# A change to a kernel

A Trainium2 kernel in Tile. Each change is traced through the code before it is run; then its result is given, and at the end why.

## The inputs

From the reference program:

~~~python
kernel_name = 'mk_recurrent_d4_jaxref_r8_51d1ce'
~~~

The reference program's inputs, by name, type and shape:

~~~text
L0_attn_x: float32 [16, 256, 128]
L0_attn_mask: bool [256, 256]
L0_attn_Wq: float32 [128, 128]
L0_attn_Wk: float32 [128, 128]
L0_attn_Wv: float32 [128, 128]
L0_attn_Wout: float32 [128, 128]
L0_ffn_Win: float32 [128, 64]
L0_ffn_bin_: float32 [64]
L0_ffn_W1: float32 [64, 16]
L0_ffn_b1: float32 [64, 16]
L0_ffn_W2: float32 [64, 16]
L0_ffn_b2: float32 [64]
L0_ffn_Wout: float32 [64, 128]
L0_ffn_bout: float32 [128]
L1_attn_W_q: float32 [128, 128]
L1_attn_b_q: float32 [128]
L1_attn_W_k: float32 [128, 128]
L1_attn_b_k: float32 [128]
L1_attn_W_v: float32 [128, 128]
L1_attn_b_v: float32 [128]
L1_attn_W_o: float32 [128, 128]
L1_attn_b_o: float32 [128]
L1_ffn_Ws: float32 [8, 128]
L1_ffn_bs: float32 [8]
L1_ffn_W1: float32 [8, 128, 128]
L1_ffn_b1: float32 [8, 128]
L1_ffn_W2: float32 [8, 128, 128]
L1_ffn_b2: float32 [8, 128]
L2_attn_ln_g: float32 [128]
L2_attn_ln_b: float32 [128]
L2_attn_W_in: float32 [128, 512]
L2_attn_conv_w: float32 [256, 1, 4]
L2_attn_conv_b: float32 [256]
L2_attn_W_xp: float32 [256, 40]
L2_attn_W_dt: float32 [8, 256]
L2_attn_dt_bias: float32 [256]
L2_attn_A_log: float32 [256, 16]
L2_attn_D_skip: float32 [256]
L2_attn_W_out: float32 [256, 128]
L2_ffn_Wr: float32 [128, 16]
L2_ffn_br: float32 [16]
L2_ffn_W1: float32 [16, 128, 512]
L2_ffn_b1: float32 [16, 512]
L2_ffn_W2: float32 [16, 512, 128]
L2_ffn_b2: float32 [16, 128]
L3_attn_Wq: float32 [128, 128]
L3_attn_bq: float32 [128]
L3_attn_Wk: float32 [128, 128]
L3_attn_bk: float32 [128]
L3_attn_Wv: float32 [128, 128]
L3_attn_bv: float32 [128]
L3_attn_Wg: float32 [128, 1]
L3_attn_bg: float32 [1]
L3_ffn_wqkv: float32 [2, 128, 1536]
L3_ffn_q_scale: float32 [2, 64]
L3_ffn_k_scale: float32 [2, 64]
L3_ffn_wo: float32 [2, 512, 128]
L3_ffn_ln_g: float32 [2, 128]
L3_ffn_ln_b: float32 [2, 128]
L3_ffn_w1: float32 [2, 128, 682]
L3_ffn_b1: float32 [2, 682]
L3_ffn_w2: float32 [2, 341, 128]
L3_ffn_b2: float32 [2, 128]
~~~

## The kernel

This version passes the check below. Parts that the changes do not touch are left out, as marked.

~~~python
import math
from contextlib import ExitStack
import numpy as np
import concourse.bass as bass
import concourse.tile as tile
from concourse import mybir
from concourse._compat import with_exitstack
F32 = mybir.dt.float32
I32 = mybir.dt.int32
BF16 = mybir.dt.bfloat16
AF = mybir.ActivationFunctionType
ALU = mybir.AluOpType
AX = mybir.AxisListType
PSUM = bass.MemoryType.PSUM
DRAM = bass.MemoryType.DRAM
P = 128
B = 16
S = 256
D = 128
NT = B * S // P
# ... lines 21 to 25 left out
def constants():
# ... lines 27 to 47 left out
    for name, t in (("cos", np.cos(freq)), ("sin", np.sin(freq))):
        first = -t if name == "sin" else t
# ... lines 50 to 60 left out
class Net:
    def __init__(self, tc, ctx, a):
        self.tc, self.nc, self.a, self.ctx = tc, tc.nc, a, ctx
# ... lines 64 to 69 left out
        self.ident = self.const("ident")
# ... lines 71 to 73 left out
        self.desc, self.before = self.const("desc"), self.const("before")
        self.mhalf = self.keep.tile([P, 32], F32, name="mhalf")
        nc.vector.memset(self.mhalf, -0.5)
    def load(self, pool, ap, name, shape=None, eng=None):
# ... lines 78 to 89 left out
        return self.load(pool, ap.partition_broadcast(P), name, shape=[P, n])
# ... lines 91 to 109 left out
    def apart(self, group, ins):
        ins = ins.ins if hasattr(ins, "ins") else ins
        self.tc.add_to_no_dep_group(group, ins)
        self.tc.declare_no_dep(ins, group=group, reason="different rows")
# ... lines 114 to 128 left out
    def norm_rows(self, pool, outs, ins, name):
        nc, n = self.nc, len(ins)
        mv = pool.tile([P, n, 2], F32, name=name + "_mv")
        for j, t in enumerate(ins):
            st = pool.tile([P, 6], F32, name=name + "_st")
# ... lines 134 to 141 left out
    def layernorm(self, again=False):
        with self.tc.tile_pool(name="ln", bufs=3) as pool, self.tc.tile_pool(
# ... lines 144 to 147 left out
    def norm_tiles(self, pool, ps, c, name, again=False):
        nc = self.nc
        tiles = range(4 * c, 4 * c + 4)
# ... lines 151 to 165 left out
        g = pool.tile([P, n, D], F32, name="gate")
# ... lines 167 to 169 left out
    def attn8(self, w, bias=None, wout=None, penalty=None):
        nc, tc = self.nc, self.tc
        scale = 1.0 / math.sqrt(8.0)
        LAG = 14
        H = 16 * B
        with ExitStack() as ctx:
            cp = ctx.enter_context(tc.tile_pool(name="at_c", bufs=1))
            pool = ctx.enter_context(tc.tile_pool(name="at", bufs=2))
            small = ctx.enter_context(tc.tile_pool(name="at_s", bufs=2))
            ep = ctx.enter_context(tc.tile_pool(name="at_e", bufs=22))
            dram = ctx.enter_context(tc.tile_pool(name="at_d", bufs=2, space=DRAM))
            psa = ctx.enter_context(tc.tile_pool(name="at_pa", bufs=3, space=PSUM))
# ... lines 182 to 187 left out
            if bias is not None:
                add = [self.column(cp, bias[n], n + "add") for n in "qk"]
# ... lines 190 to 210 left out
            def project(p, j):
                pq = psm.tile([P, 2 * S], F32, name="pm")
                nc.tensor.matmul(
                    pq, wqk[j], self.xnT[:, 2 * p * S : 2 * (p + 1) * S], start=True, stop=True
                )
                c = pool.tile([P, 2 * S], F32, name="qk")
                if bias is None:
                    nc.scalar.copy(c, pq)
                else:
                    nc.scalar.activation(c, pq, AF.Identity, bias=add[j])
                d = dram.tile([P, 2 * S], F32, name="qkd")
                nc.sync.dma_start(d, c)
                heads = d.rearrange("(g j e) s -> j e g s", g=4, j=4)
                for i in range(2):
                    out = (qbuf, kbuf)[j][(2 * p + i) % 4]
                    for r in range(4):
                        nc.sync.dma_start(
                            out[32 * r : 32 * r + 8], heads[r][:, :, i * S : (i + 1) * S]
                        )
# ... lines 230 to 246 left out
            def scores(n, m):
                pa = psa.tile([P, 2, S], F32, name="pa") if n is not None else None
# ... lines 249 to 276 left out
                if m is not None:
                    e = ep.tile([P, 2, S], F32, name="e")
                    nc.scalar.activation(e, pb, AF.Exp, scale=scale)
                    if penalty is not None:
                        eng = nc.vector if m % 16 in (2, 5, 9, 12, 15) else nc.gpsimd
# ... lines 282 to 296 left out
            def weigh(i):
                b, half = divmod(i, 2)
                po = psm.tile([P, 2, S], F32, name="pm")
                for g in range(2):
                    for k in range(2):
                        for j in range(4):
                            nc.tensor.matmul(
                                po[32 * j : 32 * j + 32, g, :],
                                vbuf[b % 3][:, k, 8 * half + 4 * g + j, :],
                                es[8 * i + 4 * g + j][:, k, :],
                                start=(k == 0),
                                stop=(k == 1),
                                tile_position=(0, 32 * j),
                            )
                for j in range(8):
                    del es[8 * i + j]
                oT = small.tile([P, 2, S], F32, name="oT")
                nc.scalar.copy(oT, po)
                pos[i] = oT
            def turn(i):
# ... lines 317 to 332 left out
                pf = pt.rearrange("p q g h e -> p (q g h) e")
# ... lines 334 to 359 left out
            parts = {}
# ... lines 361 to 402 left out
    def ffn0(self):
        nc, tc, a = self.nc, self.tc, self.a
        with ExitStack() as ctx:
# ... lines 406 to 408 left out
            psa = ctx.enter_context(tc.tile_pool(name="f0_pa", bufs=2, space=PSUM))
# ... lines 410 to 425 left out
            w1, b1, w2 = (halves(a["L0_ffn_" + n], n) for n in ("W1", "b1", "W2"))
# ... lines 427 to 430 left out
            b2 = self.load(cp, a["L0_ffn_b2"].rearrange("(p o) -> p o", o=1), "b2")
            b2w = cp.tile([64, P], F32, name="b2w")
            nc.vector.tensor_copy(b2w, b2.to_broadcast([64, P]))
            pb = psa.tile([P, 512], F32, name="pa")
# ... lines 435 to 439 left out
                pa = psa.tile([P, 512], F32, name="pa")
# ... lines 441 to 469 left out
    def attn1(self):
        nc, tc, a = self.nc, self.tc, self.a
        with ExitStack() as ctx:
            cp = ctx.enter_context(tc.tile_pool(name="a1_c", bufs=1))
            pool = ctx.enter_context(tc.tile_pool(name="a1", bufs=3))
            psa = ctx.enter_context(tc.tile_pool(name="a1_pa", bufs=3, space=PSUM))
            psb = ctx.enter_context(tc.tile_pool(name="a1_pb", bufs=3, space=PSUM))
            wT = cp.tile([P, 4, D], F32, name="wT")
            pt = psa.tile([P, 4, D], F32, name="pa")
# ... lines 479 to 494 left out
                pq = psa.tile([P, S], F32, name="pa")
# ... lines 496 to 499 left out
                pkv = psa.tile([P, 2, 2, D], F32, name="pa")
# ... lines 501 to 535 left out
                pz = psa.tile([P, S], F32, name="pa")
# ... lines 537 to 546 left out
    def first_max(self, pool, v, n_e, name):
# ... lines 548 to 550 left out
        wide = lambda t: t.rearrange("p (t o) -> p t o", o=1).to_broadcast([P, NT, n_e])
# ... lines 552 to 561 left out
        pl = ps.tile([P, NT, n_e], F32, name="tot")
# ... lines 563 to 570 left out
    def softmax_terms(self, pool, l, mx, n_e):
        nc = self.nc
        e = pool.tile([P, NT, n_e], F32, name="sm_e")
        wide = mx.rearrange("p (t o) -> p t o", o=1).to_broadcast([P, NT, n_e])
# ... lines 575 to 580 left out
    def ranks(self, pool, ps, ohs, n_e, name):
# ... lines 582 to 586 left out
        for k, oh in enumerate(ohs):
# ... lines 588 to 593 left out
            tot = ps.tile([P, NT, n_e], F32, name="tot")
# ... lines 595 to 611 left out
    def ffn1(self, ydram):
        nc, tc, a = self.nc, self.tc, self.a
        E = 8
        with ExitStack() as ctx:
# ... lines 616 to 620 left out
            b2 = self.load(cp, a["L1_ffn_b2"], "b2")
# ... lines 622 to 624 left out
            b1, wsT = cp.tile([P, E], F32, name="b1"), cp.tile([P, E], F32, name="wsT")
            with tc.tile_pool(name="f1_pr", bufs=1, space=PSUM) as ps:
                for src, dst in ((b1r, b1), (ws, wsT)):
                    pt = ps.tile([P, E], F32, name="pt")
                    nc.tensor.transpose(pt, src, self.ident[0:E, 0:E])
                    nc.vector.tensor_copy(dst, pt)
                l = self.logits(cp, ps, wsT, bs, E)
                mx, oh = self.first_max(cp, l, E, "f1")
                _, pmax = self.softmax_terms(cp, l, mx, E)
                (pre,), run, num = self.ranks(cp, ps, [oh], E, "f1")
                nc.vector.tensor_sub(run, run, num)
                place = cp.tile([P, NT, E], F32, name="place")
# ... lines 637 to 639 left out
                nc.vector.tensor_reduce(posf, place, AX.X, ALU.add)
                nc.vector.tensor_copy(pos, posf)
            psa = ctx.enter_context(tc.tile_pool(name="f1_pa", bufs=2, space=PSUM))
            psh = ctx.enter_context(tc.tile_pool(name="f1_ph", bufs=2, space=PSUM))
            psy = ctx.enter_context(tc.tile_pool(name="f1_py", bufs=3, space=PSUM))
            for c in range(NT // 4):
                xf = pool.tile([P, 4, D], F32, name="xf")
                px = psa.tile([P, 4, P], F32, name="pa")
                po = psa.tile([E, 4, P], F32, name="pa")
                for j in range(4):
                    t = 4 * c + j
                    nc.gpsimd.tensor_scalar_mul(xf[:, j, :], self.xn[:, t, :], pmax[:, t : t + 1])
                    nc.tensor.transpose(px[:, j, :], xf[:, j, :], self.ident)
                for j in range(4):
                    nc.tensor.transpose(po[:, j, :], oh[:, 4 * c + j, :], self.ident)
                xfT = pool.tile([P, 4 * P], F32, name="xfT")
                nc.vector.tensor_copy(xfT, px.rearrange("p j t -> p (j t)"))
                ohT = pool.tile([E, 4, P], F32, name="ohT")
                nc.vector.tensor_copy(ohT, po)
                pb = psa.tile([P, 4, D], F32, name="pa")
                for j in range(4):
                    nc.tensor.matmul(pb[:, j, :], ohT[:, j, :], b2, start=True, stop=True)
                y = pool.tile([P, 4, D], F32, name="y")
                nc.scalar.copy(y, pb)
                for e in range(E):
                    ph = psh.tile([P, 4 * P], F32, name="ph")
                    nc.tensor.matmul(ph, w1[:, e, :], xfT, start=True, stop=True)
                    h = pool.tile([P, 4 * P], F32, name="h")
                    nc.scalar.activation(h, ph, AF.Relu, bias=b1[:, e : e + 1])
                    py = psy.tile([P, 4, D], F32, name="py")
                    for j in range(4):
                        nc.tensor.matmul(
                            py[:, j, :], h[:, j * P : (j + 1) * P], w2[:, e, :], start=True, stop=True
                        )
                    for j in range(4):
                        nc.vector.scalar_tensor_tensor(
                            y[:, j, :],
                            py[:, j, :],
                            oh[:, 4 * c + j, e : e + 1],
                            y[:, j, :],
                            ALU.mult,
                            ALU.add,
                        )
                for j in range(4):
                    t = 4 * c + j
                    nc.gpsimd.indirect_dma_start(
                        out=ydram[:, :],
                        out_offset=bass.IndirectOffsetOnAxis(ap=pos[:, t : t + 1], axis=0),
# ... lines 688 to 690 left out
    def clear_slots(self, pool):
# ... lines 692 to 694 left out
        with self.tc.tile_pool(name="f2_z", bufs=1) as zp:
# ... lines 696 to 705 left out
    def layer2(self, ydram, consts):
        nc = self.nc
        with ExitStack() as ctx:
            fin = ctx.enter_context(self.tc.tile_pool(name="l2_f", bufs=2))
            psa = ctx.enter_context(self.tc.tile_pool(name="a2_pa", bufs=2, space=PSUM))
            at = {}
            later = lambda k, *f: at.setdefault(k, []).extend(f)
            SENT, STEPS = self.SENT, 256
            scan = self.attn2(ctx, psa, consts["scan"], later)
            f = self.xnT.rearrange("p (t d) -> p t d", d=D)
            chunk = lambda t, c: t[:, 4 * c : 4 * c + 4, :]
            first = scan["prepare"](0, None)
            for c in range(NT // 4):
                nc.sync.dma_start(
                    chunk(f, c), ydram[c * 512 : (c + 1) * 512, :].rearrange("(j p) d -> p j d", p=P)
                )
                self.gated_add(fin, 4 * c, chunk(f, c), 4)
                self.norm_tiles(fin, psa, c, "pa", again=True)
# ... lines 724 to 730 stand in the diff
                k += 1
                while k % 32 in (14, 15):
                    k += 1
                p = experts["piece"](i)
                later(k, p[0])
                later(k + 1, p[1])
            fetch = self.fetch = k + 2
# ... lines 738 to 744 stand in the diff
                    later(k, lambda c=c: self.gated_add(fin, 4 * c, chunk(f, c), 4))
                    later(k + 1, lambda c=c: self.norm_tiles(fin, psa, c, "pa"))
            mark = len(nc.cur_bb.bb.instructions)
            for k in range(max(at) + 1):
                if k < SENT:
                    for i in range(2):
                        experts["send"](2 * k + i)
                scan["step"](k, k < SENT or k >= fetch)
                for f_ in at.get(k, ()):
                    f_()
            self.pin(mark)
    SENT = 32
    def pin(self, mark):
        last = {}
        for ins in list(self.nc.cur_bb.bb.instructions)[mark:]:
            if ins.engine in last:
                self.tc.add_manual_dep(
                    ins,
                    last[ins.engine].name,
# ... lines 764 to 766 left out
            last[ins.engine] = ins
    def layer2_constants(self, cp):
# ... lines 769 to 774 left out
        an = split("A_log", "(h p) n -> p h n")
# ... lines 776 to 781 left out
        with self.tc.tile_pool(name="a2_t", bufs=1) as tp:
            taps = self.rows(tp, a["L2_attn_conv_w"].rearrange("c o k -> (c o k)"), "taps")
            wx = self.load(tp, a["L2_attn_W_in"][:, 0 : 2 * P], "wx")
            for k in range(4):
                nc.gpsimd.tensor_mul(
                    wtap[:, k, :], wx, taps.rearrange("p (c k) -> p k c", k=4)[:, k, :]
                )
        nc.scalar.activation(an, an, AF.Exp)
        nc.vector.tensor_scalar(an, an, 1e-25, -1.0, ALU.max, ALU.mult)
        scan = g, lb, win, wxp, wout, an, cb, dtb, dsk, wdt, wtap
        wr = self.load(cp, a["L2_ffn_Wr"], "wr")
# ... lines 793 to 823 stand in the diff
            d = state[gr] = {}
            busy = gr < 2
            eng = nc.vector if busy else nc.gpsimd
            def row(j):
                if j == 0:
                    d["rows"] = one.tile([P, 4, D], F32, name="rows")
                nc.scalar.activation(
                    d["rows"][:, j, :],
                    self.xn[:, t0 + j, :],
                    AF.Copy,
                    scale=self.again[:, t0 + j : t0 + j + 1],
                )
            def turn():
                d["pa"] = psa.tile([P, 512], F32, name="pa")
                for j in range(4):
                    nc.tensor.transpose(d["pa"][:, j * P : (j + 1) * P], d["rows"][:, j, :], self.ident)
            def affine():
                nc.scalar.activation(xp[:, :, 3:], seq(d["pa"]), AF.Identity, scale=g, bias=lb)
            def tap(h, k):
                if k == 0:
                    d["pi", h] = psa.tile([P, T], F32, name="pa")
# ... lines 845 to 851 left out
            def conv(h):
                if h == 0:
                    d["xz"] = pool.tile([P, 4, T], F32, name="xz")
                nc.scalar.activation(d["xz"][:, h, :], d["pi", h], AF.Identity, bias=cb[:, h : h + 1])
            def gate(h):
                d["pz", h] = psa.tile([P, T], F32, name="pa")
# ... lines 858 to 860 left out
            def gated(h):
                nc.scalar.copy(d["xz"][:, 2 + h, :], d["pz", h])
            def silu():
                nc.scalar.activation(d["xz"], d["xz"], AF.Silu)
            def down(h):
                if h == 0:
                    d["pd"] = psa.tile([P, T], F32, name="pa")
# ... lines 868 to 870 left out
            def downed():
                d["xd"] = one.tile([40, T], F32, name="xd")
                nc.scalar.copy(d["xd"], d["pd"][0:40, :])
                d["dr"] = dram.tile([40, T], F32, name="dr")
                nc.sync.dma_start(d["dr"], d["xd"])
            def up(h):
                d["pu", h] = psa.tile([P, T], F32, name="pa")
# ... lines 878 to 880 left out
            def biased(h):
                if h == 0:
                    d["dl"] = pool.tile([P, 2, T], F32, name="dl")
                nc.scalar.activation(d["dl"][:, h, :], d["pu", h], AF.Identity, bias=dtb[:, h : h + 1])
            def size():
                d["du"] = pool.tile([P, 2, T], F32, name="du")
                nc.scalar.activation(d["du"], d["dl"], AF.Abs)
            def small():
                nc.scalar.activation(d["du"], d["du"], AF.Exp, scale=-1.0)
            def plus():
                d["u"] = one.tile([P, 2, T], F32, name="u")
                nc.scalar.activation(d["u"], d["du"], AF.Identity, bias=1.0)
            def rest():
                nc.vector.scalar_tensor_tensor(
                    d["du"], d["u"], 1.0, d["du"], ALU.subtract, ALU.subtract
# ... lines 896 to 898 left out
            def exact():
                eng.tensor_sub(d["u"], d["u"], d["du"])
            def delta():
                nc.vector.scalar_tensor_tensor(d["dl"], d["dl"], 0.0, d["u"], ALU.max, ALU.add)
            def inputs():
                eng.tensor_mul(d["du"], d["dl"], d["xz"][:, 0:2, :])
                for h in range(2):
                    eng.memset(seq(d["dl"][:, h, :])[:, :, 0:1], FIRST)
# ... lines 907 to 913 stand in the diff
            parts += [(1, turn), (2, affine)]
            parts += [(3 + 5 * h + k, call(tap, h, k)) for h in range(2) for k in range(4)]
            parts += [(7, call(conv, 0)), (12, call(conv, 1))]
            parts += [(10, call(gate, 0)), (11, call(gated, 0)), (12, call(gate, 1)), (13, call(gated, 1))]
            parts += [(14, silu), (16, call(down, 0)), (17, call(down, 1)), (18, downed)]
# ... lines 919 to 925 stand in the diff
                    while parts and parts[0][0] <= cut:
                        parts.pop(0)[1]()
                    yield
                while parts and parts[0][0] < 32:
                    parts.pop(0)[1]()
                base = -32
            for r, f in parts:
# ... lines 933 to 951 stand in the diff
            gr, r = divmod(k, 32)
# ... lines 953 to 971 stand in the diff
            nc.vector.scalar_tensor_tensor(
                xc, xc, dsk[:, h : h + 1], state[gr]["py", h], ALU.mult, ALU.add
            )
        def times(gr, h):
            xz = state[gr]["xz"]
            nc.gpsimd.tensor_mul(xz[:, h, :], xz[:, h, :], xz[:, 2 + h, :])
        def project(gr, half):
            d = state[gr]
            if half == 0:
                d["po"] = psa.tile([P, 4, D], F32, name="pa")
            for j in range(2 * half, 2 * half + 2):
                for h in range(2):
                    nc.tensor.matmul(
                        d["po"][:, j, :],
                        d["xz"][:, h, j * P : (j + 1) * P],
                        wout[:, h, :],
                        start=(h == 0),
                        stop=(h == 1),
                    )
        def done(gr):
            t0 = 4 * gr
            po = state.pop(gr)["po"]
            nc.vector.tensor_add(self.s[:, t0 : t0 + 4, :], po, self.xn[:, t0 : t0 + 4, :])
        def step(k, alone):
            if k == 0:
                for i in range(AHEAD):
# ... lines 998 to 1009 stand in the diff
                for _ in prepare(ahead, 32 * (ahead - 1)):
                    pass
            if r == 0:
                if 0 < gr <= G:
                    g0, k0 = gr - 1, k + BEHIND
                    later(k0 - 2, lambda: skip(g0, 0))
                    later(k0 - 1, lambda: skip(g0, 1))
                    later(k0, lambda: times(g0, 0))
                    later(k0 + 1, lambda: times(g0, 1))
# ... lines 1019 to 1040 stand in the diff
            l = self.logits(rp, ps, wr, br, E)
            mx, oh0 = self.first_max(rp, l, E, "f2a")
            e, r = self.softmax_terms(rp, l, mx, E)
            nc.vector.tensor_copy(gate[:, 0, :], r)
            nc.vector.scalar_tensor_tensor(
                l.rearrange("p t e -> p (t e)"),
                oh0.rearrange("p t e -> p (t e)"),
                -BIG,
                l.rearrange("p t e -> p (t e)"),
                ALU.mult,
                ALU.add,
            )
            _, oh1 = self.first_max(rp, l, E, "f2b")
            pres, run, num = self.ranks(rp, ps, [oh0, oh1], E, "f2")
            last = run[:, :, K * NT - 1]
            cnt = rp.tile([P, E], F32, name="cnt")
            nc.vector.tensor_copy(cnt, last)
            nc.vector.tensor_sub(cnt[:, 1:E], cnt[:, 1:E], run[:, 0 : E - 1, K * NT - 1])
            over = rp.tile([P, E, 16], F32, name="over")
            nc.vector.tensor_tensor(
                over,
                cnt.rearrange("p (e o) -> p e o", o=1).to_broadcast([P, E, 16]),
                step[:, 0:16].rearrange("p (o m) -> p o m", o=1).to_broadcast([P, E, 16]),
                ALU.is_gt,
            )
            full = rp.tile([P, E], F32, name="full")
            nc.vector.tensor_reduce(full, over, AX.X, ALU.add)
            nc.vector.tensor_scalar_mul(full, full, float(R))
            end = rp.tile([P, E], F32, name="end")
            self.running_sum(end, full)
            shift = rp.tile([P, E], F32, name="shift")
            nc.vector.tensor_sub(shift, end, full)
            nc.vector.tensor_sub(shift[:, 1:E], shift[:, 1:E], run[:, 0 : E - 1, K * NT - 1])
            nc.vector.tensor_sub(run, run, num)
            nc.vector.tensor_add(
                run,
                run,
                shift.rearrange("p (e o) -> p e o", o=1).to_broadcast([P, E, K * NT]),
            )
            sf = rp.tile([P, K, NT], F32, name="sf")
            for k, oh in enumerate((oh0, oh1)):
                pl = rp.tile([P, NT, E], F32, name="pl")
# ... lines 1083 to 1086 left out
                nc.vector.tensor_reduce(sf[:, k, :], pl, AX.X, ALU.add)
            self.placed = nc.vector.tensor_copy(slot, sf)
            done = rp.tile([P, NB, E], F32, name="done")
            nc.vector.tensor_tensor(
                done,
                end.rearrange("p (o e) -> p o e", o=1).to_broadcast([P, NB, E]),
                step[:, 0:NB].rearrange("p (j o) -> p j o", o=1).to_broadcast([P, NB, E]),
                ALU.is_le,
            )
            bf = rp.tile([P, NB], F32, name="bf")
            nc.vector.tensor_reduce(bf, done, AX.X, ALU.add)
            nc.vector.tensor_scalar_min(bf, bf, float(E - 1))
            nc.vector.tensor_copy(bank, bf)
            pick = rp.tile([P, NB], F32, name="pick")
            nc.vector.tensor_scalar(pick, bf, row, None, ALU.is_equal)
            pb = ps.tile([P, 4, NB], F32, name="tot")
            for c in range(4):
                nc.tensor.matmul(
                    pb[:, c, :], b1[:, c * P : (c + 1) * P], pick[0:E, :], start=True, stop=True
                )
            nc.vector.tensor_copy(b1s, pb)
# ... lines 1108 to 1119 stand in the diff
            t, k = divmod(i, K)
            ins = nc.gpsimd.indirect_dma_start(
                out=xs[:, :],
                out_offset=bass.IndirectOffsetOnAxis(ap=slot[:, k, t : t + 1], axis=0),
                in_=self.xn[:, t, :],
                in_offset=None,
            )
            placed.append(self.apart("places", ins))
        def tokens(j, eng):
            if j >= NB:
                return
            xr = rp.tile([P, 2, D], F32, name="xr")
            ins = eng.dma_start(xr, xs[j * R : (j + 1) * R, :].rearrange("(q p) d -> p q d", p=P))
            self.behind(ins, placed)
            got[j] = {"xr": xr}
        def weights(j):
            if j >= NB:
                return
            reg = nc.sync.value_load(bank[0:1, j : j + 1], min_val=0, max_val=E - 1)
            w1 = wp.tile([P, F], F32, name="w1")
            nc.sync.dma_start(w1, a["L2_ffn_W1"][bass.ds(reg, 1), :, :].rearrange("o d f -> (o d) f"))
            w2 = wp.tile([P, 4, D], F32, name="w2")
# ... lines 1142 to 1148 stand in the diff
                got[j]["px"] = px = psh.tile([P, R], F32, name="ph")
                for q in range(2):
                    nc.tensor.transpose(px[:, q * P : (q + 1) * P], got[j]["xr"][:, q, :], self.ident)
        def turned(j):
            if j < NB:
                got[j]["xT"] = rp.tile([P, R], F32, name="xT")
                nc.scalar.copy(got[j]["xT"], got[j]["px"])
        def hidden(j, c2):
            if j < NB:
                got[j]["ph"] = ph = psh.tile([P, 2, R], F32, name="ph")
                for i in range(2):
                    c = 2 * c2 + i
                    nc.tensor.matmul(
                        ph[:, i, :],
                        got[j]["w1"][:, c * P : (c + 1) * P],
                        got[j]["xT"],
# ... lines 1165 to 1167 left out
        def relu(j, c2):
            if j < NB:
                if c2 == 0:
                    got[j]["h"] = pool.tile([P, 4, R], F32, name="h")
                for i in range(2):
                    c = 2 * c2 + i
                    nc.scalar.activation(
                        got[j]["h"][:, c, :], got[j]["ph"][:, i, :], AF.Relu, bias=b1s[:, c, j : j + 1]
                    )
        def result(j, q):
            if j < 0:
                return
# ... lines 1180 to 1192 stand in the diff
            if j < 0:
                return
            y = pool.tile([P, 2, D], F32, name="y")
            nc.scalar.copy(y, got.pop(j)["py"])
            nc.sync.dma_start(ys[j * R : (j + 1) * R, :].rearrange("(q p) d -> p q d", p=P), y)
        def begin():
            for j in range(3):
                tokens(j, nc.gpsimd)
            for j in range(2):
                weights(j)
            for j in range(2):
                turn(j)
                turned(j)
        def piece(i):
            j, m = divmod(i, 4)
# ... lines 1208 to 1221 left out
            return last, evict
        def bring(t):
            for k in range(K):
                gk = gp.tile([P, D], F32, name=f"got{k}")
                nc.gpsimd.indirect_dma_start(
                    out=gk[:, :],
                    out_offset=None,
                    in_=ys[:, :],
# ... lines 1230 to 1241 stand in the diff
        }
    def attn3(self):
        nc, tc, a = self.nc, self.tc, self.a
        with ExitStack() as ctx:
            cp = ctx.enter_context(tc.tile_pool(name="a3_c", bufs=1))
            pool = ctx.enter_context(tc.tile_pool(name="a3", bufs=2))
            pool3 = ctx.enter_context(tc.tile_pool(name="a3_3", bufs=3))
            dram = ctx.enter_context(tc.tile_pool(name="a3_d", bufs=1, space=DRAM))
# ... lines 1250 to 1256 left out
            with tc.tile_pool(name="a3_p", bufs=2, space=PSUM) as ps:
                pc = ps.tile([P, NT], F32, name="pc")
# ... lines 1259 to 1262 left out
                nc.vector.tensor_scalar(g, pc, bg, -1.0, ALU.add, ALU.mult)
# ... lines 1264 to 1268 left out
            nc.vector.tensor_scalar(reach, g, -1.0, 1.0, ALU.mult, ALU.add)
# ... lines 1270 to 1275 left out
            with tc.tile_pool(name="a3_t", bufs=1, space=PSUM) as ps:
                pt = ps.tile([2 * NT, P], F32, name="pt")
                nc.tensor.transpose(pt, both.rearrange("p j t -> p (j t)"), self.ident)
                nc.vector.tensor_copy(turned, pt)
            dr = dram.tile([2 * NT, P], F32, name="gates")
            nc.sync.dma_start(dr, turned)
            nc.vector.tensor_scalar_mul(g, g, -1.0)
            wide = lambda t: t.rearrange("p (o q) -> p o q", o=1).to_broadcast([P, 2, S])
            def penalty(b):
                rows = pool3.tile([P, 2, S], F32, name="rows")
# ... lines 1286 to 1292 left out
                def fetch():
                    for j in range(2):
                        t = j * NT + 2 * b
                        nc.sync.dma_start(
                            rows[:, j, :],
                            dr[t : t + 2, :].rearrange("t p -> (t p)").partition_broadcast(P),
                        )
                def rest():
                    nc.scalar.activation(u, gi, AF.Identity, scale=-1.0, bias=1.0)
# ... lines 1302 to 1305 left out
                def near():
                    nc.gpsimd.tensor_sub(sc, wide(pw), dist)
                def inner():
                    nc.gpsimd.tensor_mul(lo, lo, wide(u))
                    nc.gpsimd.tensor_mul(hi, hi, wide(gi))
                def outer():
                    nc.gpsimd.tensor_sub(hi, wide(gi), hi)
                def summed():
                    nc.gpsimd.tensor_add(lo, lo, hi)
                def bounded():
                    nc.vector.scalar_tensor_tensor(pen, sc, 1.0, lo, ALU.min, ALU.mult)
# ... lines 1317 to 1324 left out
    def ffn3(self, out=None):
# ... lines 1326 to 1328 left out
        with ExitStack() as ctx:
            cp = ctx.enter_context(tc.tile_pool(name="f3_c", bufs=1))
            wp = ctx.enter_context(tc.tile_pool(name="f3_w", bufs=2))
# ... lines 1332 to 1334 left out
            nc.vector.tensor_copy(unseen[0], self.ident)
# ... lines 1336 to 1338 left out
            for l in range(2):
# ... lines 1340 to 1358 left out
                d["b1"] = wp.tile([P, 2, 3], F32, name="b1")
# ... lines 1360 to 1371 left out
        with tc.tile_pool(name="f3_g", bufs=3) as pool:
# ... lines 1373 to 1392 left out
    def local_attention(self, X, d, unseen):
        nc, tc = self.nc, self.tc
        with ExitStack() as ctx:
            pool = ctx.enter_context(tc.tile_pool(name="la", bufs=2))
            one = ctx.enter_context(tc.tile_pool(name="la_1", bufs=1))
            rp = ctx.enter_context(tc.tile_pool(name="la_r", bufs=3))
# ... lines 1399 to 1401 left out
            psc = ctx.enter_context(tc.tile_pool(name="la_ps", bufs=2, space=PSUM))
# ... lines 1403 to 1406 left out
            wide = lambda t: t.rearrange("p (o e) -> p o e", o=1).to_broadcast([P, 8, t.shape[1]])
# ... lines 1408 to 1411 left out
            def begin(b):
                rows[b] = {}
                pt = psm.tile([P, S], F32, name="pm")
                for t in range(2):
                    nc.tensor.transpose(pt[:, t * P : (t + 1) * P], X[:, 2 * b + t, :], self.ident)
                hT = hTs[b % 3]
                nc.vector.tensor_copy(hT[0:64, :], pt[0:64, :])
                nc.vector.tensor_copy(hT[64:128, 1:S], pt[64:128, 0 : S - 1])
                rows[b]["ss"] = vp.tile([P, 2, 2, 8], F32, name="ss")
                rows[b]["rot"] = rp.tile([P, 2, 2, 512], F32, name="rot")
            def times(b, t, j):
                pj = psm.tile([P, 512], F32, name="pm")
                nc.tensor.matmul(
                    pj,
                    hTs[b % 3][:, t * P : (t + 1) * P],
                    d["qkv"][:, j * 512 : (j + 1) * 512],
                    start=True,
                    stop=True,
                )
                return pj
# ... lines 1432 to 1473 left out
            def scores(b, u):
                qT, kT, r = rows[b]["q"], rows[b]["k"], rows[b]["r"]
                ps = [psc.tile([P, 2, 2, P], F32, name="ps") for _ in range(2)]
# ... lines 1477 to 1494 left out
                for i in range(2):
# ... lines 1496 to 1503 left out
                    for c in range(2):
                        for w in range(2):
                            nc.scalar.activation(
# ... lines 1507 to 1509 left out
                                scale=r[:, w, 0, h + 2 * c : h + 2 * c + 1],
# ... lines 1511 to 1529 left out
            def weigh(b, c):
                po = pso.tile([P, S], F32, name="po")
                pT, v = rows[b].pop(("pT", c)), rows[b]["v"]
                for k, w, q0, n in ((0, 0, 0, P), (1, 1, 0, 64), (2, 1, 64, 64)):
                    for i in range(2):
                        hs = slice(64 * (2 * c + i), 64 * (2 * c + i) + 64)
                        nc.tensor.matmul(
                            po[64 * i : 64 * i + 64, P * w + q0 : P * w + q0 + n],
                            v[:, k, hs],
                            pT[:, i, w, q0 : q0 + n],
                            start=True,
                            stop=True,
                            tile_position=(0, 64 * i),
                        )
                if c == 0:
                    rows[b]["o"] = pool.tile([P, 4, S], F32, name="oT")
                nc.scalar.copy(rows[b]["o"][:, c, :], po)
# ... lines 1547 to 1584 left out
    def gated_mlp(self, X, d, shift):
        nc, tc = self.nc, self.tc
        with ExitStack() as ctx:
            pool = ctx.enter_context(tc.tile_pool(name="gm", bufs=2))
            psm = ctx.enter_context(tc.tile_pool(name="gm_pm", bufs=2, space=PSUM))
            psh = ctx.enter_context(tc.tile_pool(name="gm_ph", bufs=4, space=PSUM))
            psy = ctx.enter_context(tc.tile_pool(name="gm_py", bufs=2, space=PSUM))
            b2 = d["b2"].rearrange("p (o d) -> p o d", o=1).to_broadcast([P, 4, D])
            for c4 in range(NT // 4):
# ... lines 1594 to 1617 left out
                for c, o, m in CHUNKS:
                    pg = psh.tile([P, 512], F32, name="ph")
# ... lines 1620 to 1632 left out
                py = psy.tile([P, 4, D], F32, name="py")
# ... lines 1634 to 1645 left out
def network(ctx: ExitStack, tc: tile.TileContext, a: dict, out: bass.AP):
# ... lines 1647 to 1653 left out
    net.clear_slots(ctx.enter_context(tc.tile_pool(name="places", bufs=1, space=DRAM)))
    ydram = ctx.enter_context(tc.tile_pool(name="f1_d", bufs=1, space=DRAM)).tile([NT * P, D], F32, name="f1_y")
    with tc.tile_pool(name="l2_c", bufs=1, side="right") as consts:
        consts = net.layer2_constants(consts)
# ... lines 1658 to 1678 left out
~~~

## The check

Each version is built for the chip and then run in the instruction-level simulator with its race detector on. The run must end, and the outputs must be finite and agree with the reference within bounds. A version can fail by a data race, a semaphore race, a deadlock, NaN or inf, wrong values, a read of memory that it has not written, or a refusal by the build. The simulator fills memory that was never written with NaN and refuses most reads of bytes that still belong to an earlier tile. Tile gives a tile its slot at its first write; tiles of one tag take their slots in the order in which the code first writes them, while other ready work may be reordered; a deadlock over slots is found when the kernel is built.

## Change 1, to the kernel above

~~~diff
--- before.py
+++ after.py
@@ -724,7 +724,8 @@
                 next(first, None)
             for _ in first:
                 pass
-            experts = self.ffn2(ctx, consts["experts"])
+            experts = self.ffn2(ctx, consts["experts"], f)
+            scan["begin"]()
             k = SENT + 1
             later(k, experts["begin"])
             for i in range(experts["pieces"]):
@@ -738,7 +739,7 @@
             for t in range(NT):
                 k = fetch + 3 * t // 4
                 later(k, lambda t=t: experts["bring"](t))
-                later(k + 3, lambda t=t: experts["weigh"](t, f))
+                later(k + 3, lambda t=t: experts["weigh"](t))
                 if t % 4 == 3:
                     c = t // 4
                     k = max(k + 4, STEPS + 11 if c == 7 else 0)
@@ -793,31 +794,29 @@
         br = self.rows(cp, a["L2_ffn_br"], "br")
         b1 = self.load(cp, a["L2_ffn_b1"], "b1")
         step, row = self.const("step", cp), self.const("row", cp)
-        first = cp.tile([P, P], F32, name="first")
-        nc.gpsimd.memset(first, 0.0)
-        nc.gpsimd.memset(first[0:1, :], 1.0)
-        return {"scan": scan, "experts": (wr, br, b1, step, row, first)}
+        return {"scan": scan, "experts": (wr, br, b1, step, row)}
     def attn2(self, ctx, psa, consts, later):
         nc, tc, a = self.nc, self.tc, self.a
         NS, T = 2, 2 * S
         N, G = 16, B // 2
         FIRST = 1e28
-        AHEAD, BEHIND = 3, 3
+        AHEAD, BEHIND = 4, 5
         STEPS = 2 * N * G
         enter = lambda name, bufs, **kw: ctx.enter_context(tc.tile_pool(name=name, bufs=bufs, **kw))
         one = enter("a2_1", 1)
         pool = enter("a2", 2)
-        dap, stp, hcp = enter("a2_da", AHEAD + 2), enter("a2_st", 3), enter("a2_hc", BEHIND + 2)
-        bc = enter("a2_b", 4)
+        dap, stp, hcp = enter("a2_da", 3), enter("a2_st", 2), enter("a2_hc", 3)
+        bc = enter("a2_b", 2)
         dram = enter("a2_d", 2, space=DRAM)
-        psd = enter("a2_db", 1, space=PSUM)
-        psy = enter("a2_py", 1, space=PSUM)
         g, lb, win, wxp, wout, an, cb, dtb, dsk, wdt, wtap = consts
         xpads = [one.tile([P, NS, S + 3], F32, name=f"xpad{j}") for j in range(2)]
         for t in xpads:
             nc.gpsimd.memset(t[:, :, 0:3], 0.0)
         seq = lambda t: t.rearrange("p (b s) -> p b s", s=S)
-        state = {}
+        state, banks = {}, {}
+        def begin():
+            banks["db"] = enter("a2_db", 1, space=PSUM)
+            banks["py"] = enter("a2_py", 1, space=PSUM)
         def prepare(gr, base):
             t0 = 4 * gr
             xp = xpads[gr % 2]
@@ -907,7 +906,7 @@
             def broadcast(n):
                 for i, name in ((8, "bn"), (24, "cn")):
                     d[name, n] = self.load(
-                        bc, d["dr"][i + n, :].partition_broadcast(P), name, shape=[P, T]
+                        bc, d["dr"][i + n : i + n + 2, :].partition_broadcast(P), name, shape=[P, 2, T]
                     )
             call = lambda f, *x: (lambda: f(*x))
             parts = [(r - 3, call(row, r)) for r in range(4)]
@@ -919,7 +918,7 @@
             parts += [(19, call(up, 0)), (19, call(up, 1)), (20, call(biased, 0)), (20, call(biased, 1))]
             parts += [(21, size), (21, small), (22, plus), (23, rest), (23, log), (24, exact)]
             parts += [(25, delta), (26, inputs)]
-            parts += [(27 + 2 * n, call(broadcast, n)) for n in range(N)]
+            parts += [(29 + 2 * n, call(broadcast, n)) for n in range(0, N, 2)]
             parts.sort(key=lambda p: p[0])
             if base is None:
                 for cut in (2, 7, 13, 18, 20, 22, 26):
@@ -933,19 +932,26 @@
                 later(max(base + r, 0), f)
         def decay(k):
             gr, r = divmod(k, 32)
-            n, h = divmod(r, 2)
+            h, n = r // 2 % 2, r // 4 * 2 + r % 2
             d = state[gr]
-            d["da", r] = dap.tile([P, T], F32, name="dab")
-            nc.scalar.activation(d["da", r], d["dl"][:, h, :], AF.Exp, scale=an[:, h, n : n + 1])
+            if r % 2 == 0:
+                d["da", r] = dap.tile([P, 2, T], F32, name="dab")
+            nc.scalar.activation(
+                d["da", r - r % 2][:, r % 2, :], d["dl"][:, h, :], AF.Exp, scale=an[:, h, n : n + 1]
+            )
         def states(k, alone):
             gr, r = divmod(k, 32)
-            n, h = divmod(r, 2)
+            h, n = r // 2 % 2, r // 4 * 2
             d = state[gr]
-            db = psd.tile([P, T], F32, name="dbb")
-            mul = nc.vector.tensor_mul(db, d["du"][:, h, :], d["bn", n])
-            outputs(k - 1, mul)
-            d["st", r] = stp.tile([P, T], F32, name="st")
-            nc.vector.tensor_tensor_scan(d["st", r], d.pop(("da", r)), db, 0.0, ALU.mult, ALU.add)
+            db = banks["db"].tile([P, 2, T], F32, name="dbb")
+            du = d["du"][:, h, :].rearrange("p (o t) -> p o t", o=1).to_broadcast([P, 2, T])
+            mul = nc.vector.tensor_mul(db, du, d["bn", n])
+            outputs(k - 2, mul)
+            d["st", r] = stp.tile([P, 2, T], F32, name="st")
+            wide = lambda t: t.rearrange("p o t -> p (o t)")
+            nc.vector.tensor_tensor_scan(
+                wide(d["st", r]), wide(d.pop(("da", r))), wide(db), 0.0, ALU.mult, ALU.add
+            )
             if alone:
                 outputs(k, None)
         def outputs(k, mul):
@@ -953,19 +959,19 @@
             if k < 0 or ("st", r) not in state[gr]:
                 return
             d = state[gr]
-            d["hc", r] = hcp.tile([P, T], F32, name="hc")
+            d["hc", r] = hcp.tile([P, 2, T], F32, name="hc")
             eng = nc.gpsimd if mul is not None else nc.vector
-            ins = eng.tensor_mul(d["hc", r], d.pop(("st", r)), d["cn", r // 2])
+            ins = eng.tensor_mul(d["hc", r], d.pop(("st", r)), d["cn", r // 4 * 2])
             if mul is not None:
                 self.after(ins, mul)
         def sums(k):
             gr, r = divmod(k, 32)
-            n, h = divmod(r, 2)
+            h, n = r // 2 % 2, r // 4 * 2 + r % 2
             d = state[gr]
             if n == 0:
-                d["py", h] = psy.tile([P, T], F32, name=f"py{h}")
+                d["py", h] = banks["py"].tile([P, T], F32, name=f"py{h}")
             nc.tensor.matmul(
-                d["py", h], self.ident, d.pop(("hc", r)), start=(n == 0), stop=(n == N - 1)
+                d["py", h], self.ident, d["hc", r - r % 2][:, r % 2, :], start=(n == 0), stop=(n == N - 1)
             )
         def skip(gr, h):
             xc = state[gr]["xz"][:, h, :]
@@ -998,12 +1004,13 @@
                     decay(i)
             if k + AHEAD < STEPS:
                 decay(k + AHEAD)
-            if k < STEPS:
-                states(k, alone)
-            elif k == STEPS:
-                outputs(k - 1, None)
             if 0 <= k - BEHIND < STEPS:
                 sums(k - BEHIND)
+            if k < STEPS:
+                if k % 2 == 0:
+                    states(k, alone)
+            elif k == STEPS:
+                outputs(k - 2, None)
             gr, r = divmod(k, 32)
             ahead = 1 if k == 0 else gr + 2 if r == 16 else G
             if ahead < G:
@@ -1019,22 +1026,19 @@
                     later(k0 + 3, lambda: project(g0, 0))
                     later(k0 + 4, lambda: project(g0, 1))
                     later(k0 + 5, lambda: done(g0))
-        return {"prepare": prepare, "step": step}
-    def ffn2(self, ctx, consts):
+        return {"prepare": prepare, "begin": begin, "step": step}
+    def ffn2(self, ctx, consts, f):
         nc, tc, a = self.nc, self.tc, self.a
         E, F, NB, R = 16, 512, SLOTS // 256, 256
         K = 2
         side = {"side": "right"}
         enter = lambda name, bufs, **kw: ctx.enter_context(tc.tile_pool(name=name, bufs=bufs, **side, **kw))
         cp = enter("f2_c", 1)
-        wr, br, b1, step, row, first = consts
+        wr, br, b1, step, row = consts
         slot = cp.tile([P, K, NT], I32, name="slot")
         gate = cp.tile([P, K, NT], F32, name="gate")
         bank = cp.tile([P, NB], I32, name="bank")
         b1s = cp.tile([P, 4, NB], F32, name="b1s")
-        b2s = [cp.tile([P, D], F32, name=f"b2{j}") for j in range(3)]
-        for t in b2s:
-            nc.gpsimd.memset(t, 0.0)
         with tc.tile_pool(name="f2_r", bufs=1, **side) as rp, tc.tile_pool(
             name="f2_pr", bufs=1, space=PSUM, **side
         ) as ps:
@@ -1108,12 +1112,32 @@
             nc.vector.tensor_mul(e, e, oh1)
             nc.vector.tensor_reduce(gate[:, 1, :], e, AX.X, ALU.add)
             nc.vector.tensor_mul(gate[:, 1, :], gate[:, 1, :], r)
+            nc.vector.tensor_add(e, e, oh0)
+            nc.vector.tensor_mul(
+                e, e, r.rearrange("p (t o) -> p t o", o=1).to_broadcast([P, NT, E])
+            )
+            pg = ps.tile([P, 4, P], F32, name="tot")
+            for i in range(4):
+                nc.tensor.transpose(
+                    pg[:, i, :], e[:, 8 * i : 8 * i + 8, :].rearrange("p t e -> p (t e)"), self.ident
+                )
+            gT = rp.tile([P, 4, P], F32, name="gT")
+            nc.scalar.copy(gT, pg)
+            b2 = rp.tile([P, 8, D], F32, name="b2")
+            nc.gpsimd.memset(b2, 0.0)
+            for j in range(8):
+                nc.sync.dma_start(b2[E * j : E * j + E, j, :], a["L2_ffn_b2"])
+            for c in range(NT // 4):
+                pf = ps.tile([P, 4, P], F32, name="tot")
+                o = 4 * (c % 2)
+                nc.tensor.matmul(pf, gT[:, c // 2, :], b2[:, o : o + 4, :], start=True, stop=True)
+                nc.scalar.copy(f[:, 4 * c : 4 * c + 4, :], pf)
         xs, ys = self.xs, self.ys
         wp = enter("f2_w", 3)
         pool = enter("f2", 2)
         rp = enter("f2_x", 3)
         gp = enter("f2_g", 6)
-        psh = enter("f2_ph", 2, space=PSUM)
+        psh = enter("f2_ph", 1, space=PSUM)
         psy = enter("f2_py", 1, space=PSUM)
         placed, got = [], {}
         def send(i):
@@ -1142,7 +1166,6 @@
             nc.sync.dma_start(
                 w2, a["L2_ffn_W2"][bass.ds(reg, 1), :, :].rearrange("o (c p) d -> p (o c) d", p=P)
             )
-            nc.sync.dma_start(b2s[j % 3][0:1, :], a["L2_ffn_b2"][bass.ds(reg, 1), :])
             got[j].update(w1=w1, w2=w2)
         def turn(j):
             if j < NB:
@@ -1180,13 +1203,12 @@
             if q == 0:
                 got[j]["py"] = psy.tile([P, 2, D], F32, name="py")
             py, h, w2 = (got[j][n] for n in ("py", "h", "w2"))
-            nc.tensor.matmul(py[:, q, :], first, b2s[j % 3], start=True, stop=False)
             for c in range(4):
                 nc.tensor.matmul(
                     py[:, q, :],
                     h[:, c, q * P : (q + 1) * P],
                     w2[:, c, :],
-                    start=False,
+                    start=(c == 0),
                     stop=(c == 3),
                 )
         def store(j):
@@ -1230,12 +1252,12 @@
                     in_offset=bass.IndirectOffsetOnAxis(ap=slot[:, k, t : t + 1], axis=0),
                 )
                 got["rows", t, k] = gk
-        def weigh(t, f):
-            g0, g1 = (got.pop(("rows", t, k)) for k in range(K))
-            nc.scalar.activation(f[:, t, :], g0, AF.Copy, scale=gate[:, 0, t : t + 1])
-            nc.vector.scalar_tensor_tensor(
-                f[:, t, :], g1, gate[:, 1, t : t + 1], f[:, t, :], ALU.mult, ALU.add
-            )
+        def weigh(t):
+            for k in range(K):
+                nc.vector.scalar_tensor_tensor(
+                    f[:, t, :], got.pop(("rows", t, k)), gate[:, k, t : t + 1], f[:, t, :],
+                    ALU.mult, ALU.add,
+                )
         return {
             "send": send, "begin": begin, "piece": piece, "pieces": 4 * NB + 4, "bring": bring,
             "weigh": weigh,
~~~

### Trace

1. The hunks, in order.
 - layer2: `ffn2` receives `f`. `scan["begin"]()` runs after it. `weigh` loses its second argument.
 - constants: `first` is dropped.
 - attn2: AHEAD goes 3→4 and BEHIND 3→5. dap has 3 slots, stp 2, hcp 3, bc 2. The PSUM pools open in `begin`. `dbb` becomes [P,2,T].
 - broadcast: loads two rows of `dr`, at part 29+2n for even n.
 - decay, states, outputs, sums: work in pairs over n, with a new r→(h,n) map.
 - step: `sums` comes before `states`, and `states` runs on even k only.
 - ffn2: `b2s` and the bias matmul are removed. A gate-weighted bias is written into `f`. psh goes 2→1.
 - weigh: two accumulating vector operations.

2. PSUM banks. T = 512, so `dbb` [P,2,512] F32 is 4 KiB, two banks. `a2_pa` takes 2, `dbb` 2, py0 and py1 2, `f2_ph` 1, `f2_py` 1: 8 in all. `begin` runs after `f2_pr` has closed. The total is exactly full and it fits.

3. Is the index map consistent? For r = 0,1,2,3,4, decay gives (h,n) = (0,0),(0,1),(1,0),(1,1),(0,2). `states` at r=2 gives h=1, n=0 and pops ("da",2), which decay 2 created and decays 2 and 3 filled. At r=30 it gives h=1, n=14. The keys agree.

4. Does a double-length scan carry state from n into n+1? `inputs` sets `dl` to 1e28 at column 0 of each sequence, and `an` is at most -1e-25, so exp(-1000 or less) = 0 at column 0 of both halves. The multiplier there is zero, so the state restarts.

5. Operands. The scan reads one PSUM input (`db`) and one SBUF input. The multiply has both inputs in SBUF and writes fp32 to PSUM. GpSimd's `outputs` reads `st` and `cn` and writes `hc`, all SBUF. These are legal by the Trainium skill's PSUM page.

6. Ring depths for the pair tiles.
 - dap: at even k, pairs k/2, k/2+1 and k/2+2 are live: 3 slots.
 - st: pair p is written at step 2p and read at 2p+2, before the next st is created.
 - hc: pair p is written at 2p+2 and read by sums at 2p+5 and 2p+6. Pair p+3 is written at 2p+8.
 - bn/cn: tile n is loaded at 32gr+2n-3 and last read at 32gr+2n+4. Tile n+4 is loaded at 32gr+2n+5.
 None of these asks for a slot before its last reader is issued.

7. py tiles. Sums of r=29 run at step 34 of the count from the group's start, and sums of r=31 at 36. skip(0) is at 37-2=35 and skip(1) at 36, after `step`. The next py0 is written at 37 and the next py1 at 39. This holds.

8. Bias into `f`. `e` becomes the second term's softmax value plus `oh0`, times `r`, which equals both gates. The transposes give rows (t,e), and `b2` is block diagonal at rows 16j and block j. With o = 4*(c%2), the four tiles of chunk c match. The memset covers `b2` before the DMAs, and `f` is written before `weigh` adds to it. With the bias matmul gone, c=0 has start=True. The arithmetic is right.

9. What else moves with BEHIND? At k=32, g0=0 and k0=37: times at 37 and 38, project(0,0) at 37+3=40, project(0,1) at 41, done at 42. Before, k0=35: project at 38 and 39. `prepare(2, 32)` was called at k=16 (`gr + 2 if r == 16`) and registered conv(0) at 32+7=39, tap(0,0) at 35 and tap(1,0) at 32+8=40.

10. Question: which xz slot does conv(0) of group 2 take? `d["xz"]` comes from `pool`, bufs=2, so group 2's tile needs group 0's slot. Group 0's xz is still read by project(0,0) at 40 and project(0,1) at 41: `d["xz"][:, h, j * P : (j + 1) * P]`. So conv(0) at 39, on ScalarE, waits for PE work traced later. That alone is no deadlock: in the passing version project(0,1) sits in the same step 39, registered after conv, and needs no new slot.

11. Can project(0,0) run while conv waits? It first writes `d["po"] = psa.tile(...)`, tag "pa", two slots. The order of "pa" tiles from step 33 on is:
 - turn's pa at 33, slot A, freed by affine at 34.
 - pi,0 at 35, slot B, last reader conv(0) at 39.
 - at step 40, `at[40]` holds tap(1,0) first (registered at k=16), then project(0,0) (registered at k=32). So pi,1 takes slot A, and po must take slot B.
 Slot B is released only when conv(0) has read pi,0: `nc.scalar.activation(d["xz"][:, h, :], d["pi", h], ...)`. Slot A is no alternative, since pi,1 is read by conv(1) at 32+12=44, later on ScalarE.

12. The cycle: conv(0) of group 2 waits for xz of group 0; that waits for project(0,0); that waits for po's slot; that waits for pi,0's release; that waits for conv(0).

13. Is there an escape by reordering? Tiles of one tag are first written in code order, so po cannot precede pi,1. `pin` also chains instructions of each engine through `last[ins.engine]`. Other pools do not help: the expert pieces use "ph" and "py". Extra "pa" users would not free pi,0 earlier. Taps 845-851 are left out, but the allocation `if k == 0: d["pi", h] = psa.tile` and conv's read are printed.

14. Does the old timing avoid it? There po came at 38, before pi,1 at 40: pa→A, pi,0→B, po→A. Project ran without conv(0), which matches the version that passes. The larger BEHIND moved po behind pi,1.

15. Remaining places. `partition_broadcast` on a two-row view is not shown in its definition; every printed use is on one dimension, so nothing is concluded. With psh at one slot, px is evicted by `turned` and each ph by `relu`; the schedule in 1208-1221 is left out.

16. Weighing. The index maps, scan resets, bank count and bias fold hold. The slot cycle over xz and "pa" at steps 39-40 is fixed by code order and is met on every schedule, while the kernel is being built. The forecast is a deadlock.

Verdict before the run: it deadlocks (chance of passing: 5 in 100).

### Result

The version deadlocked.

~~~text
DeadlockException: Deadlock detected!
Tile xz_8121 (needed by I-8122, InstActivation from kernel.py::854) is waiting for a slot of tag 'xz' (without tag= or offset=, a tile's tag is its name) of pool 'a2' (bufs=2); all of that tag's slots are held by xz_7048, xz_7624.
Tile pa_8137 (needed by I-8138, InstMatmult from kernel.py::990) is waiting for a slot of tag 'pa' (without tag= or offset=, a tile's tag is its name) of pool 'a2_pa' (bufs=2); all of that tag's slots are held by pa_8048, pa_8135.
If the tiles on a line above must be live at the same time, raise bufs= for their tag or give some of them another tag.
  line 1697, in kernel: with tile.TileContext(nc) as tc:
~~~

## Trying a fix

Steps 10 to 12 found it. xz_8121 is group 2's xz at `conv(0)`; xz_7048 and xz_7624 belong to groups 0 and 1. pa_8137 is `po`; pa_8048 and pa_8135 are `pi,0` and `pi,1`. Both projections must be traced before step 40.

~~~diff
--- before.py
+++ after.py
@@ -1022,9 +1022,9 @@
                     later(k0 - 2, lambda: skip(g0, 0))
                     later(k0 - 1, lambda: skip(g0, 1))
-                    later(k0, lambda: times(g0, 0))
-                    later(k0 + 1, lambda: times(g0, 1))
-                    later(k0 + 3, lambda: project(g0, 0))
-                    later(k0 + 4, lambda: project(g0, 1))
-                    later(k0 + 5, lambda: done(g0))
+                    later(k0 - 1, lambda: times(g0, 0))
+                    later(k0, lambda: times(g0, 1))
+                    later(k0 + 1, lambda: project(g0, 0))
+                    later(k0 + 2, lambda: project(g0, 1))
+                    later(k0 + 3, lambda: done(g0))
         return {"prepare": prepare, "begin": begin, "step": step}
     def ffn2(self, ctx, consts, f):
~~~

Skips stay at 35 and 36, the gates move to 36 and 37, the projections to 38 and 39, `done` to 40. `po` takes the slot `affine` freed, so both projections finish without `conv(0)`, and `pi,1` follows. No storage is added, and each gate still follows its skip. The remaining risk is a hidden fault in the single `ph` slot, whose piece schedule is left out, or in later steps or values. Chance of passing: 82 in 100.

The patched version passed the check.

The pass confirms that moving both projections, with their gates and `done`, removes the cycle; no hunk was run alone, and the patched version was not run on a chip. It cures the fault and keeps `BEHIND = 5`. It gives up one step between `times(g0, 1)` and `project(g0, 0)`. The cause's "must be traced before step 40" is too strong: a third `xz` slot would also let `conv(0)` proceed, if SBUF has room.

## Why change 1 failed

The deciding rule comes from the check's description: tiles of one tag are first written in code order, and a slot cycle is found while the kernel is built. Before the change nothing in the pools protected these lines. The smaller lag did: with k0 = 35, `later(k0 + 3, lambda: project(g0, 0))` fell at step 38, and both projections were traced before tap(1,0).

On a chip. The build stops while the instructions are being ordered, so no program exists and nothing reaches a chip.

The trace in hindsight. The forecast was right, by the real cause; steps 9 to 12 decided it.

Recounting finds one slip beside the cause. Step 6 puts the read of `st` and the write of `hc` at 2p+2, but in steps where `alone` holds (k below 32, or from `fetch` on) `outputs(k, None)` does both at 2p. Pair p+3 is then written at 2p+6, after that step's `sums`, so the conclusion of step 6 stands. Step 14's contrast also holds.

Step 15 left two doubts open, the two-row `partition_broadcast` and the single `psh` slot, the latter resting on the left-out schedule of the pieces. The patched version keeps both and passes, so neither fails this check. It also keeps the bank total, index pairs, ring depths and bias fold of steps 2 to 8.

To carry over. When a pipeline lag such as `BEHIND` changes, recompute the step of every deferred piece and list the first writes of each shared tag in code order, ties by registration included. Then check that no tile waits on a slot whose release, directly or through other waits for slots, data or engine order, depends on the work that this tile is holding up.
